# A change to a kernel

A Trainium2 kernel in Tile for eight cores. Each change is traced through the code before it is run; then its result is given, and at the end why.

## The inputs

From the reference program:

~~~python
kernel_name = 'mk_sandwich_d1_jaxref_r4_0dc602'
_drawn_inputs = setup_float32
def setup_float32(seed: int=0):
    np.random.seed(seed)
    _w = jnp.asarray
    def _L0_attn_setup():
        import jax, jax.numpy as jnp
        import numpy as np
        D_MODEL = 256
        NUM_HEADS = 16
        D_K = D_MODEL // NUM_HEADS
        B, S = (4, 512)
        key = jax.random.key(0)
        k1, k2, k3 = jax.random.split(key, 3)
        x = jax.random.normal(k1, (B, S, D_MODEL), dtype=jnp.float32)
        w_qkv = jax.random.normal(k2, (3, NUM_HEADS, D_K, D_MODEL), dtype=jnp.float32) / np.sqrt(D_MODEL)
        w_o = jax.random.normal(k3, (D_MODEL, D_MODEL), dtype=jnp.float32) / np.sqrt(D_MODEL)
        return {'x': x, 'w_qkv': w_qkv, 'w_o': w_o}
    _L0_attn_in = _L0_attn_setup()
    def _L0_ffn_setup():
        import jax, jax.numpy as jnp
        import numpy as np
        D_MODEL, D_FF, RANK = (256, 1024, 64)
        B, S = (4, 1024)
        key = jax.random.key(0)
        ks = jax.random.split(key, 7)
        return {'x': jax.random.normal(ks[0], (B, S, D_MODEL), dtype=jnp.float32), 'U1': jax.random.normal(ks[1], (D_MODEL, RANK), dtype=jnp.float32) * 0.02, 'V1': jax.random.normal(ks[2], (RANK, D_FF), dtype=jnp.float32) * 0.02, 'b1': jnp.zeros((D_FF,), dtype=jnp.float32), 'U2': jax.random.normal(ks[3], (D_FF, RANK), dtype=jnp.float32) * 0.02, 'V2': jax.random.normal(ks[4], (RANK, D_MODEL), dtype=jnp.float32) * 0.02, 'b2': jnp.zeros((D_MODEL,), dtype=jnp.float32)}
    _L0_ffn_in = _L0_ffn_setup()
    _d = {'L0_attn_x': _L0_attn_in['x'], 'L0_attn_w_qkv': _L0_attn_in['w_qkv'], 'L0_attn_w_o': _L0_attn_in['w_o'], 'L0_ffn_U1': _L0_ffn_in['U1'], 'L0_ffn_V1': _L0_ffn_in['V1'], 'L0_ffn_b1': _L0_ffn_in['b1'], 'L0_ffn_U2': _L0_ffn_in['U2'], 'L0_ffn_V2': _L0_ffn_in['V2'], 'L0_ffn_b2': _L0_ffn_in['b2']}
    _x0 = _d['L0_attn_x']
    _d['L0_attn_x'] = jax.random.normal(jax.random.fold_in(jax.random.key(0), 1), (8, 1024, 256), dtype=_x0.dtype)
    del _x0
    return _d
def setup_float32(seed=0):
    import zlib
    import numpy as np
    out = dict(_drawn_inputs(seed))
    spreads = {'L0_ffn_b1': (0.0, 0.1), 'L0_ffn_b2': (0.0, 0.1)}
    factors = {'L0_ffn_U1': 3.59, 'L0_ffn_V1': 3.605}
    for name, (base, spread) in spreads.items():
        noise = np.random.default_rng([zlib.crc32(name.encode()), seed]).standard_normal(out[name].shape)
        drawn = base * np.exp(spread * noise) if base else spread * noise
        out[name] = jnp.asarray(drawn.astype(out[name].dtype))
    for name, factor in factors.items():
        out[name] = (out[name] * factor).astype(out[name].dtype)
    return out
def setup_inputs():
    return {k: jnp.asarray(v).astype(jnp.bfloat16) for k, v in setup_float32(0).items()}
~~~

## The kernel

This version passes the check below.

~~~python
from contextlib import ExitStack
from concourse import mybir
from concourse.libnrt import ArmIdentity
from concourse.kernels.custom_comms.operand import get_peer_info
import concourse.bass as bass
from concourse.masks import make_identity
FP = mybir.dt.float32
BF = mybir.dt.bfloat16
AF = mybir.ActivationFunctionType
ALU = mybir.AluOpType
EPS = 1e-5
NCH = 4
CW = 256
def input_shard_spec():
    return {"L0_attn_x": (("core_a", "core_b", "hbm"), None, None)}
def kernel(tc, ins, outs):
    nc = tc.nc
    out = outs[0]
    x_d = ins["L0_attn_x"][0].rearrange("(c t p) m -> c p t m", c=NCH, p=128)
    wqkv_d = ins["L0_attn_w_qkv"].rearrange("q h k m -> (q h k) m").rearrange("(r p) m -> p r m", p=128)
    with tc.sbuf_pool(name="const", bufs=1) as cp, \
         tc.sbuf_pool(name="work", bufs=2) as wp, \
         tc.sbuf_pool(name="ptp", bufs=8) as ptp, tc.sbuf_pool(name="gsp", bufs=3) as gp_, \
         tc.psum_pool(name="psp", bufs=1) as psp:
        def bank(b, n=1, dt=FP):
            t = psp.tile([128, 512 * n], FP, name=f"bank{b}_{n}", offset=2048 * b)
            return t[:] if dt == FP else t[:].bitcast(dt)
        pair_n = [0]
        def pair():
            pair_n[0] += 1
            return 2 * ((pair_n[0] - 1) % 3)
        def ms(dt=FP):
            return bank(7, 1, dt)
        xs = [cp.tile([128, 2, 256], BF, name=f"x{c}") for c in range(NCH)]
        wq_sb = cp.tile([128, 6, 256], BF, name="wq_sb")
        wo_sb = cp.tile([128, 2, 256], BF, name="wo_sb")
        u1 = cp.tile([128, 2, 64], BF, name="u1")
        v1 = cp.tile([128, 1024], BF, name="v1")
        u2 = cp.tile([128, 8, 64], BF, name="u2")
        v2 = cp.tile([128, 256], BF, name="v2")
        v2c = cp.tile([128, 1, 256], BF, name="v2c")
        nc.sync.dma_start(out=xs[0][:], in_=x_d[0])
        nc.gpsimd.memset(v1[64:128, :], 0.0)
        nc.gpsimd.memset(v2[64:128, :], 0.0)
        nc.scalar.dma_start(out=wq_sb[:], in_=wqkv_d)
        for c in range(1, NCH):
            nc.sync.dma_start(out=xs[c][:], in_=x_d[c])
        nc.sync.dma_start(out=wo_sb[:], in_=ins["L0_attn_w_o"].rearrange("(r p) d -> p r d", p=128))
        nc.sync.dma_start(out=u1[:], in_=ins["L0_ffn_U1"].rearrange("(c p) r -> p c r", p=128))
        nc.sync.dma_start(out=v1[0:64, :], in_=ins["L0_ffn_V1"][:, :])
        nc.sync.dma_start(out=v1[64:65, :], in_=ins["L0_ffn_b1"][:].unsqueeze(0))
        nc.sync.dma_start(out=u2[:], in_=ins["L0_ffn_U2"].rearrange("(c p) r -> p c r", p=128))
        nc.sync.dma_start(out=v2[0:64, :], in_=ins["L0_ffn_V2"][:, :])
        nc.sync.dma_start(out=v2[64:65, :], in_=ins["L0_ffn_b2"][:].unsqueeze(0))
        warm = cp.tile([128, 512], BF, name="warm")
        ident = cp.tile([128, 128], BF, name="ident")
        nhalf = cp.tile([128, 2], FP, name="nhalf")
        par = cp.tile([128, 2], FP, name="par")
        wT = cp.tile([128, 3, 2, 256], BF, name="wT")
        woT = cp.tile([128, 2, 256], BF, name="woT")
        va = cp.tile([128, 8, 16, 17], BF, name="va")
        xT = [cp.tile([128, 2, CW], BF, name=f"xT{c}") for c in range(NCH)]
        qs = [cp.tile([128, 2, CW], BF, name=f"qs{c}") for c in range(NCH)]
        qp2 = [cp.tile([128, 2, 8, CW], BF, name=f"qp{c}") for c in range(2)]
        qp = [qp2[c % 2] for c in range(NCH)]
        kT = [cp.tile([128, 2, CW], BF, name=f"kT{c}") for c in range(NCH)]
        x1 = [cp.tile([128, 2, 256], FP, name=f"x1_{c}") for c in range(NCH)]
        res = [cp.tile([128, 256], BF, name=f"res{i}") for i in range(8)]
        pT1 = [cp.tile([128, CW], BF, name=f"pT1_{c}") for c in range(5)]
        qf = [cp.tile([128, 128], BF, name=f"qf{i}") for i in range(8)]
        every = [cp.tile([128, 8, 256], BF, name=f"ev{i}") for i in range(8)]
        def stats(src, tag, split=False):
            k = len(src)
            st = wp.tile([128, 2, 6], FP, name="st" + tag)
            mv = wp.tile([128, 2, 2], FP, name="mv" + tag)
            rs = wp.tile([128, 2], FP, name="rs" + tag)
            for t in range(k):
                nc.vector.bn_stats(st[:, t, :], src[t])
            def rest():
                for t in range(k):
                    nc.vector.bn_aggr(mv[:, t, :], st[:, t, :])
                ve = wp.tile([128, 2], FP, name="ve" + tag)
                nc.vector.tensor_scalar(ve[:, 0:k], mv[:, 0:k, 1], EPS, None, op0=ALU.add)
                nc.gpsimd.tensor_tensor(rs[:, 0:k], ve[:, 0:k], nhalf[:, 0:k], op=ALU.pow)
                return mv, rs
            return rest if split else rest()
        def ln_T(src, dst, tag, split=False):
            k = len(src)
            if split:
                rest = stats(src, tag, True)
                yield -1
                mv, rs = rest()
            else:
                mv, rs = stats(src, tag)
            yield -2
            xn = wp.tile([128, 2, 256], BF, name="xn" + tag)
            for t in range(k):
                nc.vector.tensor_scalar(xn[:, t, :], src[t], mv[:, t, 0:1], rs[:, t:t + 1],
                                        op0=ALU.subtract, op1=ALU.mult)
            yield 1
            to_T([xn[:, t, :] for t in range(k)], dst)
            yield 2
        def to_T(src, dst):
            k = len(src)
            ps = ms(BF)[:, 0:256 * k].rearrange("p (a q) -> p a q", a=2)
            for mc in range(2):
                for t in range(k):
                    nc.tensor.transpose(ps[:, mc, t * 128:(t + 1) * 128], src[t][:, mc * 128:(mc + 1) * 128], ident[:])
            nc.vector.tensor_copy(dst, ps)
        def wtrans(i):
            ps = bank(pair(), 1, BF)
            for r in range(2):
                for mc in range(2):
                    nc.tensor.transpose(ps[:, mc * 256 + r * 128:mc * 256 + r * 128 + 128],
                                        wq_sb[:, 2 * i + r, mc * 128:(mc + 1) * 128], ident[:])
            dst = wT[:, i, :, :].rearrange("p c d -> p (c d)")
            return lambda: nc.scalar.copy(dst, ps[:, 0:512])
        def pad_op(eng, c, s_, b, T):
            eng.tensor_scalar(qp[c][32 * s_:32 * s_ + 32, T, 2 * s_ + b, :], qs[c][32 * s_:32 * s_ + 32, T, :],
                              par[32 * s_:32 * s_ + 32, b:b + 1], None, op0=ALU.mult)
        def qk_mm(c, qk, T, dst):
            for mc in range(2):
                nc.tensor.matmul(dst, lhsT=wT[:, qk, mc, T * 128:(T + 1) * 128], rhs=xT[c][:, mc, :], start=(mc == 0), stop=(mc == 1))
        def prep0():
            src = [xs[0][:, t, :] for t in range(2)]
            mv, rs = stats(src, "z")
            yield
            xn = wp.tile([128, 2, 256], BF, name="xnz")
            for t in range(2):
                nc.vector.tensor_scalar(xn[:, t, :], src[t], mv[:, t, 0:1], rs[:, t:t + 1], op0=ALU.subtract, op1=ALU.mult)
            yield
            to_T([xn[:, t, :] for t in range(2)], xT[0][:])
            yield
            pb, pk = pair(), pair()
            q0, q1 = bank(pb)[:, 0:256], bank(pb + 1)[:, 0:256]
            k0, k1 = bank(pk)[:, 0:256], bank(pk + 1)[:, 0:256]
            qk_mm(0, 0, 0, q0)
            qk_mm(0, 1, 0, k0)
            qk_mm(0, 0, 1, q1)
            qk_mm(0, 1, 1, k1)
            nc.vector.tensor_copy(qs[0][:, 0, :], q0)
            nc.scalar.copy(kT[0][:, 0, :], k0)
            for j in range(8):
                if j < 6:
                    pad_op(nc.vector, 0, j // 2, j % 2, 0)
                else:
                    nc.scalar.activation(qp[0][96:128, 0, j, :], q0[96:128, :], AF.Copy, scale=par[96:128, j % 2:j % 2 + 1])
            nc.scalar.copy(kT[0][:, 1, :], k1)
            nc.vector.tensor_copy(qs[0][:, 1, :], q1)
            yield
            for j in range(8):
                pad_op(nc.vector, 0, j // 2, j % 2, 1)
                if j == 2:
                    yield
            yield
        def v_gen(c):
            ps = ms().rearrange("p (t d) -> p t d", t=2)
            for t in range(2):
                for mc in range(2):
                    nc.tensor.matmul(ps[:, t, :], lhsT=xT[c][:, mc, t * 128:(t + 1) * 128], rhs=wT[:, 2, mc, :],
                                     start=(mc == 0), stop=(mc == 1))
            nc.vector.tensor_copy(va[:, 2 * c:2 * c + 2, :, 0:16], ps.rearrange("p t (h d) -> p t h d", d=16))
            yield 2
        def prep(c):
            yield from ln_T([xs[c][:, t, :] for t in range(2)], xT[c], "a", c == 1)
            pb = pair()
            ps = [bank(pb + qk).rearrange("p (t q) -> p t q", t=2) for qk in range(2)]
            for T in range(2):
                qk_mm(c, 0, T, ps[0][:, T, :])
            nc.vector.tensor_copy(qs[c][:], ps[0])
            yield 1
            for T in range(2):
                qk_mm(c, 1, T, ps[1][:, T, :])
            nc.vector.tensor_copy(kT[c][:], ps[1])
            yield -1
            while c >= 2 and now[0] + 2 < last_S[2 * c - 3]:
                yield -1
            if c == 1:
                for s_ in range(4):
                    for b in range(2):
                        pad_op(nc.vector, c, s_, b, slice(0, 2))
            else:
                for h in range(8):
                    nc.sync.dma_start(out=qp[c][16 * h:16 * h + 16, :, h, :], in_=qs[c][16 * h:16 * h + 16, :, :])
            yield 1
            yield from v_gen(c)
        def wo_prep():
            ps = ms(BF)[:, 0:512].rearrange("p (a b) -> p a b", a=2)
            for r in range(2):
                for dc in range(2):
                    nc.tensor.transpose(ps[:, dc, r * 128:(r + 1) * 128], wo_sb[:, r, dc * 128:(dc + 1) * 128], ident[:])
            centre(woT, ps, 128, 2)
            yield 2
        def centre(dst, src, p, k):
            st = wp.tile([128, 2, 6], FP, name="stw")
            mv = wp.tile([128, 2, 2], FP, name="mvw")
            for j in range(k):
                nc.vector.bn_stats(st[0:p, j, :], src[:, j, :])
            for j in range(k):
                nc.vector.bn_aggr(mv[0:p, j, :], st[0:p, j, :])
            for j in range(k):
                nc.vector.tensor_scalar(dst[:, j, :], src[:, j, :], mv[0:p, j, 0:1], None, op0=ALU.subtract)
        def v2_prep():
            centre(v2c, v2[:].unsqueeze(1), 128, 1)
            yield 1
        units = [(0, 0, 0), (1, 0, 1), (1, 0, 0), (0, 1, 0), (1, 1, 1), (1, 1, 0)]
        for i in range(2, 8):
            units += [(i, 0, i), (i, 1, i)] + [(i, T, kb) for T in range(2) for kb in range(i)]
        N = len(units)
        a_order = [0, 3, 1, 2, 4, 5] + list(range(6, N))
        first_of, last_of, last_S = {}, {}, {}
        for n in a_order:
            first_of.setdefault(units[n][0], n)
            last_of[units[n][0]] = n
            last_S[units[n][0]] = max(n, last_S.get(units[n][0], 0))
        pieces = [(0, 1), (2, 3), (4, 5), (6,), (7,)]
        piece_of = {i: k for k, p in enumerate(pieces) for i in p}
        st_sc, st_pt, st_av, st_at = {}, {}, {}, {}
        def S(n):
            i, T, kb = units[n]
            sc = bank(pair(), 2).rearrange("p (h q) -> p h q", h=8)
            st_sc[n] = sc
            kk = kT[kb // 2][:, T, (kb % 2) * 128:(kb % 2) * 128 + 128]
            for b in range(2):
                nc.tensor.matmul(sc[:, 4 * b:4 * b + 4, :], lhsT=kk, rhs=qp[i // 2][:, T, 4 * b:4 * b + 4, (i % 2) * 128:(i % 2) * 128 + 128],
                                 start=True, stop=True)
        def E(n):
            i, T, kb = units[n]
            sc = st_sc.pop(n)
            pt = ptp.tile([128, 8, 128], BF, name="pt")
            st_pt[n] = pt
            nc.scalar.activation(pt[:], sc, AF.Exp, scale=0.25)
            if kb == i:
                nc.gpsimd.affine_select(out=pt[:], in_=pt[:], pattern=[[0, 8], [1, 128]],
                                        base=0, channel_multiplier=-1, compare_op=ALU.is_ge, fill=0.0)
        def A(n):
            i, T, kb = units[n]
            pt = st_pt.pop(n)
            first, last = n == first_of[i], n == last_of[i]
            if first:
                st_av[i] = bank(6)[:, 0:272].rearrange("p (h d) -> p h d", d=17)
            av = st_av[i]
            for hh in range(8):
                nc.tensor.matmul(av[:, T * 8 + hh, :], lhsT=pt[:, hh, :], rhs=va[:, kb, T * 8 + hh, :],
                                 start=(first and hh == 0), stop=last, skip_group_check=True)
            if last:
                p = piece_of[i]
                t = pieces[p].index(i)
                if t == 0:
                    st_at[p] = wp.tile([128, 2, 256], BF, name=f"at{p}")
                rc = wp.tile([128, 16], FP, name="rc")
                nc.vector.reciprocal(rc[:], av[:, :, 16])
                nc.vector.tensor_tensor(st_at[p][:, t, :].rearrange("p (h d) -> p h d", d=16), av[:, :, 0:16],
                                        rc[:].unsqueeze(2).to_broadcast([128, 16, 16]), op=ALU.mult)
                if t == len(pieces[p]) - 1:
                    add(post(p), 0 if p == 4 else 2)
        def tok(tile_list, p):
            return [tile_list[i // 2][:, i % 2, :] for i in pieces[p]]
        def post(p):
            k = len(pieces[p])
            W = 128 * k
            at = st_at[p]
            nc.gpsimd.memset(pT1[p][64:128, 0:W], 1.0)
            for i in pieces[p]:
                nc.gpsimd.memset(qf[i][64:128, :], 1.0)
            aT = wp.tile([128, 2, CW], BF, name="aT")
            to_T([at[:, t, :] for t in range(k)], aT[:, :, 0:W])
            yield 2
            ps = ms().rearrange("p (t m) -> p t m", t=2)
            for t in range(k):
                for dc in range(2):
                    nc.tensor.matmul(ps[:, t, :], lhsT=aT[:, dc, t * 128:(t + 1) * 128], rhs=woT[:, dc, :],
                                     start=(dc == 0), stop=(dc == 1))
            mv, rs = stats([ps[:, t, :] for t in range(k)], "b")
            yield ("hold", -2)
            xr, x1r = tok(xs, p), tok(x1, p)
            for t in range(k):
                nc.vector.scalar_tensor_tensor(x1r[t], ps[:, t, :], rs[:, t:t + 1], xr[t], op0=ALU.mult, op1=ALU.add)
            yield -1
            hT = wp.tile([128, 2, CW], BF, name="hT")
            yield from ln_T(x1r, hT[:, :, 0:W], "c")
            pp = ms()[0:64, 0:W]
            for mc in range(2):
                nc.tensor.matmul(pp, lhsT=u1[:, mc, :], rhs=hT[:, mc, 0:W], start=(mc == 0), stop=(mc == 1))
            nc.vector.tensor_copy(pT1[p][0:64, 0:W], pp)
            yield 1
        gst, fst = {}, {}
        def H(i):
            ph = bank(pairH(i), 2)
            p = piece_of[i]
            o = 128 * pieces[p].index(i)
            for f in range(8):
                nc.tensor.matmul(ph[:, f * 128:(f + 1) * 128], lhsT=v1[:, f * 128:(f + 1) * 128], rhs=pT1[p][:, o:o + 128], start=True, stop=True)
            fst[i] = ph
        def G(i):
            gst[i] = gp_.tile([128, 8, 128], BF, name="gs")
            nc.scalar.activation(gst[i][:], fst[i].rearrange("p (f q) -> p f q", f=8), AF.Gelu_apprx_tanh)
        def Q(i):
            pq = bank(6)[0:64, 0:128]
            for f in range(8):
                nc.tensor.matmul(pq, lhsT=u2[:, f, :], rhs=gst[i][:, f, :], start=(f == 0), stop=(f == 7))
            nc.vector.tensor_copy(qf[i][0:64, :], pq)
        def F(i):
            ps = bank(hp[2] + i % 2)[:, 0:256]
            nc.tensor.matmul(ps, lhsT=qf[i][:], rhs=v2c[:, 0, :], start=True, stop=True)
            fst[i] = ps, stats([ps], f"d{i % 2}")[1]
        def O(i):
            ps, rs = fst[i]
            nc.vector.scalar_tensor_tensor(res[i][:], ps, rs[:, 0:1], x1[i // 2][:, i % 2, :], op0=ALU.mult, op1=ALU.add)
            send(i)
        def pairH(i):
            return hp[i % 2]
        bg = []
        now = [0]
        held = []
        def add(gen, d=0, front=False, pe=True):
            e = [now[0] + d, gen, pe]
            bg.insert(0, e) if front else bg.append(e)
            return e
        def advance(e):
            try:
                r = next(e[1])
            except StopIteration:
                if e in bg:
                    bg.remove(e)
                return False
            if isinstance(r, tuple):
                held.append(e)
                r = r[1]
            e[0] = now[0] + abs(r)
            e[2] = r > 0
            return True
        def step(force=False, pe=True):
            for e in held or list(bg):
                if force or e[0] <= now[0] and (pe or not e[2]):
                    if e in held:
                        held.remove(e)
                    if advance(e):
                        return
        def finish(e):
            while held:
                advance(held.pop())
            while advance(e):
                while held:
                    advance(held.pop())
        with ExitStack() as tail, tc.manual_schedule(engines={mybir.EngineType.PE, mybir.EngineType.Activation, mybir.EngineType.DVE, mybir.EngineType.Pool}):
            nc.vector.memset(warm[:], 0.0)
            make_identity(nc, ident[:])
            nc.gpsimd.memset(nhalf[:], -0.5)
            nc.vector.memset(qp[0][:, 0, :, :], 0.0)
            nc.gpsimd.memset(qp[0][:, 1, :, :], 0.0)
            wps = bank(6)
            def heat(k):
                for _ in range(k):
                    nc.tensor.matmul(wps, lhsT=warm[:, 0:128], rhs=warm[:], start=True, stop=True)
            heat(9)
            nc.vector.tensor_reduce(par[:], ident[:].rearrange("p (s b d) -> p b s d", b=2, d=16), op=ALU.add, axis=mybir.AxisListType.XY)
            p0 = prep0()
            next(p0)
            wt = [wtrans(i) for i in range(3)]
            wt[0]()
            wt[1]()
            next(p0)
            pe = {1: add(prep(1), 0, False, False)}
            step(True)
            next(p0)
            step(True)
            heat(2)
            next(p0)
            wt[2]()
            step(True)
            S(0)
            nc.gpsimd.memset(qp[1][:, 0, :, :], 0.0)
            next(p0)
            step(True)
            next(p0)
            nc.gpsimd.memset(va[:, :, :, 16:17], 1.0)
            nc.gpsimd.memset(qp[1][:, 1, :, :], 0.0)
            S(1)
            step(True)
            nxt = 0
            ready_av = 0
            for n in range(N):
                now[0] = n
                if n + 2 < N:
                    i2 = units[n + 2][0]
                    if n + 2 >= 6 and n + 2 == first_of[i2] and i2 % 2 == 0:
                        finish(pe[i2 // 2])
                    S(n + 2)
                E(n)
                for _ in range(2):
                    if nxt < N:
                        m = a_order[nxt]
                        i, T, kb = units[m]
                        if n < m + (3 if kb == i else 2) or (m == first_of[i] and n < ready_av):
                            break
                        A(m)
                        nxt += 1
                        if m == last_of[i]:
                            ready_av = n + 2
                if n == 3:
                    pe[2] = add(prep(2), 0, True, False)
                if n == 8:
                    add(wo_prep(), 0, True)
                if n == 44:
                    add(v2_prep(), 0, False, False)
                if n == 18:
                    pe[3] = add(prep(3), 0, True, False)
                if n == 0:
                    step(True)
                    step(True)
                    add(v_gen(0), 0, True)
                elif n == 1:
                    step(True)
                elif n >= 4:
                    step(pe=n % 2 == 0 or n >= 42)
            cc = tail.enter_context(tc.collective(replica_groups=[list(range(8))], shared_outs=[e[:] for e in every], sems=8))
            od = out.rearrange("r (i p) m -> i p r m", p=128)
            home = {ArmIdentity(k, n=128).logical: ArmIdentity(k, n=128).pa for k in range(128)}
            def send(i):
                for arm in tc.SwitchCoreId([mybir.EngineType.Pool, mybir.EngineType.SP], n=128):
                    rank = arm.logical % 8
                    base = arm.logical - rank
                    if rank != 0:
                        to = get_peer_info(arm.pa, home[base])
                        cc.remote_dma(every[i][:, rank, :], res[i][:], remote_sem=cc.sems[i], pid=to.peer_pid,
                                      routing_id=to.peer_routing_id, dma_engine_mask=to.peer_dma_mask)
                    else:
                        if i == 0:
                            cc.wait_entry_barrier(synchronizes=[])
                        inc = sum(bin(get_peer_info(home[base + r], arm.pa).peer_dma_mask).count("1") for r in range(1, 8))
                        cc.wait_inc(cc.sems[i], inc, acquire=[every[i][:]])
                        nc.sync.dma_start(out=od[i][:, 1:8, :], in_=every[i][:, 1:8, :])
                        nc.sync.dma_start(out=od[i][:, 0, :], in_=res[i][:])
            while bg:
                step(True)
            hp = [pair(), pair(), pair()]
            def heat2(k):
                ps = bank(hp[2])
                for _ in range(k):
                    nc.tensor.matmul(ps, lhsT=warm[:, 0:128], rhs=warm[:], start=True, stop=True)
            H(0)
            while nxt < N - 1:
                A(a_order[nxt])
                nxt += 1
            H(1)
            A(a_order[nxt])
            heat2(4)
            chain = bg.pop()[1]
            next(chain)
            heat2(2)
            for i in range(7):
                G(i)
                if i in (0, 2, 4, 5, 6):
                    next(chain)
                if i < 1:
                    heat2(2)
                Q(i)
                if i < 5:
                    H(i + 2)
                if i >= 1:
                    O(i - 1)
                F(i)
            for _ in chain:
                pass
            H(7)
            G(7)
            O(6)
            Q(7)
            F(7)
            O(7)
~~~

## The check

Each version is built for the chip and then run in the instruction-level simulator with its race detector on. The run must end, and the outputs must be finite and agree with the reference within bounds. A version can fail by a data race, a semaphore race, a deadlock, NaN or inf, wrong values, a read of memory that it has not written, or a refusal by the build. The simulator fills memory that was never written with NaN and refuses most reads of bytes that still belong to an earlier tile. Tile gives a tile its slot at its first write; tiles of one tag take their slots in the order in which the code first writes them, while other ready work may be reordered; a deadlock over slots is found when the kernel is built.

## Change 1, to the kernel above

~~~diff
--- before.py
+++ after.py
@@ -8,8 +8,11 @@
 BF = mybir.dt.bfloat16
 AF = mybir.ActivationFunctionType
 ALU = mybir.AluOpType
+AX = mybir.AxisListType
 EPS = 1e-5
+SAFE = 4 * 60.0
 NCH = 4
+ENG = [mybir.EngineType.PE, mybir.EngineType.Activation, mybir.EngineType.DVE, mybir.EngineType.Pool]
 CW = 256
 def input_shard_spec():
     return {"L0_attn_x": (("core_a", "core_b", "hbm"), None, None)}
@@ -56,6 +59,9 @@
         ident = cp.tile([128, 128], BF, name="ident")
         nhalf = cp.tile([128, 2], FP, name="nhalf")
         par = cp.tile([128, 2], FP, name="par")
+        ind = cp.tile([128, 8], FP, name="ind")
+        big = cp.tile([128, NCH, 2, 2], FP, name="big")
+        flag = cp.tile([1, 1], mybir.dt.int32, name="flag")
         wT = cp.tile([128, 3, 2, 256], BF, name="wT")
         woT = cp.tile([128, 2, 256], BF, name="woT")
         va = cp.tile([128, 8, 16, 17], BF, name="va")
@@ -67,6 +73,10 @@
         x1 = [cp.tile([128, 2, 256], FP, name=f"x1_{c}") for c in range(NCH)]
         res = [cp.tile([128, 256], BF, name=f"res{i}") for i in range(8)]
         pT1 = [cp.tile([128, CW], BF, name=f"pT1_{c}") for c in range(5)]
+        low = cp.tile([128, 128], FP, name="low")
+        lowT = cp.tile([128, 128], FP, name="lowT")
+        identf = cp.tile([128, 128], FP, name="identf")
+        ones8 = cp.tile([8, 128], FP, name="ones8")
         qf = [cp.tile([128, 128], BF, name=f"qf{i}") for i in range(8)]
         every = [cp.tile([128, 8, 256], BF, name=f"ev{i}") for i in range(8)]
         def stats(src, tag, split=False):
@@ -173,6 +183,7 @@
                 qk_mm(c, 1, T, ps[1][:, T, :])
             nc.vector.tensor_copy(kT[c][:], ps[1])
             yield -1
+            largest(c)
             while c >= 2 and now[0] + 2 < last_S[2 * c - 3]:
                 yield -1
             if c == 1:
@@ -184,6 +195,81 @@
                     nc.sync.dma_start(out=qp[c][16 * h:16 * h + 16, :, h, :], in_=qs[c][16 * h:16 * h + 16, :, :])
             yield 1
             yield from v_gen(c)
+        def largest(c):
+            for j, t in enumerate((qs[c], kT[c])):
+                nc.vector.tensor_reduce(big[:, c, j, :], t[:], op=ALU.max, axis=AX.X, apply_absolute_value=True)
+        def guard():
+            bm = wp.tile([128, 2, 2], FP, name="bm")
+            pr = wp.tile([128, 2], FP, name="pr")
+            nc.vector.tensor_reduce(bm[:], big[:].rearrange("p c j t -> p j t c"), op=ALU.max, axis=AX.X)
+            nc.vector.tensor_tensor(pr[:], bm[:, 0, :], bm[:, 1, :], op=ALU.mult)
+            ps = ms()[0:1, 0:16]
+            for T in range(2):
+                nc.tensor.matmul(ps[:, 8 * T:8 * T + 8], lhsT=pr[:, T:T + 1], rhs=ind[:], start=True, stop=True)
+            tb = wp.tile([1, 1], FP, name="tb")
+            nc.vector.tensor_reduce(tb[:], ps, op=ALU.max, axis=AX.X)
+            nc.vector.tensor_scalar(flag[:], tb[:], SAFE, None, op0=ALU.is_gt)
+            yield 2
+        def exact(i):
+            c, o = i // 2, 128 * (i % 2)
+            if i % 2 == 0:
+                for T in range(2):
+                    nc.vector.tensor_tensor(qp[c][:, T, :, :], qs[c][:, T, :].unsqueeze(1).to_broadcast([128, 8, CW]),
+                                            ind[:].unsqueeze(2).to_broadcast([128, 8, CW]), op=ALU.mult)
+            mx = wp.tile([128, 16], FP, name="mx")
+            for T in range(2):
+                for h in range(8):
+                    sc = bank(hp[2], 2)
+                    for kb in range(i + 1):
+                        nc.tensor.matmul(sc[:, kb * 128:kb * 128 + 128], lhsT=qp[c][:, T, h, o:o + 128],
+                                         rhs=kT[kb // 2][:, T, (kb % 2) * 128:(kb % 2) * 128 + 128], start=True, stop=True)
+                    nc.vector.tensor_tensor(sc[:, i * 128:i * 128 + 128], sc[:, i * 128:i * 128 + 128], low[:], op=ALU.add)
+                    nc.vector.tensor_reduce(mx[:, T * 8 + h:T * 8 + h + 1], sc[:, 0:i * 128 + 128], op=ALU.max, axis=AX.X, negate=True)
+            mps = ms()[0:8, 0:256].rearrange("p (t q) -> p t q", t=2)
+            for T in range(2):
+                nc.tensor.transpose(mps[:, T, :], mx[:, 8 * T:8 * T + 8], identf[:])
+            mp = wp.tile([8, 2, 8, 128], FP, name="mp")
+            for T in range(2):
+                nc.vector.tensor_tensor(mp[:, T, :, :], mps[:, T, :].unsqueeze(1).to_broadcast([8, 8, 128]),
+                                        identf[0:8, 0:8].unsqueeze(2).to_broadcast([8, 8, 128]), op=ALU.mult)
+            av = bank(6)[:, 0:272].rearrange("p (h d) -> p h d", d=17)
+            for T in range(2):
+                for kb in range(i + 1):
+                    sc = bank(hp[2], 2).rearrange("p (h q) -> p h q", h=8)
+                    for b in range(2):
+                        nc.tensor.matmul(sc[:, 4 * b:4 * b + 4, :], lhsT=kT[kb // 2][:, T, (kb % 2) * 128:(kb % 2) * 128 + 128],
+                                         rhs=qp[c][:, T, 4 * b:4 * b + 4, o:o + 128], start=True, stop=False)
+                        nc.tensor.matmul(sc[:, 4 * b:4 * b + 4, :], lhsT=ones8[:], rhs=mp[:, T, 4 * b:4 * b + 4, :], start=False, stop=True)
+                    pt = ptp.tile([128, 8, 128], BF, name="pt")
+                    if kb == i:
+                        nc.vector.tensor_tensor(sc, sc, lowT[:].unsqueeze(1).to_broadcast([128, 8, 128]), op=ALU.add)
+                    nc.scalar.activation(pt[:], sc, AF.Exp, scale=0.25)
+                    for hh in range(8):
+                        nc.tensor.matmul(av[:, T * 8 + hh, :], lhsT=pt[:, hh, :], rhs=va[:, kb, T * 8 + hh, :],
+                                         start=(T == 0 and kb == 0 and hh == 0), stop=(T == 1 and kb == i), skip_group_check=True)
+            normalise(i, av)
+        def fallback():
+            nc.gpsimd.memset(low[:], 0.0)
+            nc.gpsimd.affine_select(out=lowT[:], in_=low[:], pattern=[[1, 128]], base=0, channel_multiplier=-1,
+                                    compare_op=ALU.is_ge, fill=-1e30)
+            nc.gpsimd.affine_select(out=low[:], in_=low[:], pattern=[[-1, 128]], base=0, channel_multiplier=1,
+                                    compare_op=ALU.is_ge, fill=-1e30)
+            nc.gpsimd.memset(ones8[:], 1.0)
+            make_identity(nc, identf[:])
+            for i in range(8):
+                exact(i)
+            for p in range(4):
+                for _ in post(p):
+                    pass
+            for i in range(2):
+                H(i, fst[i])
+        def normalise(i, av):
+            p = piece_of[i]
+            t = pieces[p].index(i)
+            rc = wp.tile([128, 16], FP, name="rc")
+            nc.vector.reciprocal(rc[:], av[:, :, 16])
+            nc.vector.tensor_tensor(st_at[p][:, t, :].rearrange("p (h d) -> p h d", d=16), av[:, :, 0:16],
+                                    rc[:].unsqueeze(2).to_broadcast([128, 16, 16]), op=ALU.mult)
         def wo_prep():
             ps = ms(BF)[:, 0:512].rearrange("p (a b) -> p a b", a=2)
             for r in range(2):
@@ -247,11 +333,8 @@
                 p = piece_of[i]
                 t = pieces[p].index(i)
                 if t == 0:
-                    st_at[p] = wp.tile([128, 2, 256], BF, name=f"at{p}")
-                rc = wp.tile([128, 16], FP, name="rc")
-                nc.vector.reciprocal(rc[:], av[:, :, 16])
-                nc.vector.tensor_tensor(st_at[p][:, t, :].rearrange("p (h d) -> p h d", d=16), av[:, :, 0:16],
-                                        rc[:].unsqueeze(2).to_broadcast([128, 16, 16]), op=ALU.mult)
+                    st_at[p] = cp.tile([128, 2, 256], BF, name=f"at{p}")
+                normalise(i, av)
                 if t == len(pieces[p]) - 1:
                     add(post(p), 0 if p == 4 else 2)
         def tok(tile_list, p):
@@ -285,8 +368,8 @@
             nc.vector.tensor_copy(pT1[p][0:64, 0:W], pp)
             yield 1
         gst, fst = {}, {}
-        def H(i):
-            ph = bank(pairH(i), 2)
+        def H(i, ph=None):
+            ph = bank(pairH(i), 2) if ph is None else ph
             p = piece_of[i]
             o = 128 * pieces[p].index(i)
             for f in range(8):
@@ -343,7 +426,7 @@
             while advance(e):
                 while held:
                     advance(held.pop())
-        with ExitStack() as tail, tc.manual_schedule(engines={mybir.EngineType.PE, mybir.EngineType.Activation, mybir.EngineType.DVE, mybir.EngineType.Pool}):
+        with ExitStack() as tail, tc.manual_schedule(engines=set(ENG)):
             nc.vector.memset(warm[:], 0.0)
             make_identity(nc, ident[:])
             nc.gpsimd.memset(nhalf[:], -0.5)
@@ -354,7 +437,8 @@
                 for _ in range(k):
                     nc.tensor.matmul(wps, lhsT=warm[:, 0:128], rhs=warm[:], start=True, stop=True)
             heat(9)
-            nc.vector.tensor_reduce(par[:], ident[:].rearrange("p (s b d) -> p b s d", b=2, d=16), op=ALU.add, axis=mybir.AxisListType.XY)
+            nc.vector.tensor_reduce(par[:], ident[:].rearrange("p (s b d) -> p b s d", b=2, d=16), op=ALU.add, axis=AX.XY)
+            nc.vector.tensor_reduce(ind[:], ident[:].rearrange("p (h d) -> p h d", d=16), op=ALU.add, axis=AX.X)
             p0 = prep0()
             next(p0)
             wt = [wtrans(i) for i in range(3)]
@@ -402,6 +486,13 @@
                     pe[2] = add(prep(2), 0, True, False)
                 if n == 8:
                     add(wo_prep(), 0, True)
+                if n == 4:
+                    largest(0)
+                if n == 46:
+                    gd = add(guard(), 0, True)
+                if n == 54:
+                    finish(gd)
+                    unsafe = nc.values_load(flag[:], engines=ENG, min_val=0, max_val=1)
                 if n == 44:
                     add(v2_prep(), 0, False, False)
                 if n == 18:
@@ -447,6 +538,8 @@
             A(a_order[nxt])
             heat2(4)
             chain = bg.pop()[1]
+            with tc.If(unsafe > 0, preferred_fallthrough_block=False):
+                fallback()
             next(chain)
             heat2(2)
             for i in range(7):
~~~

### Trace

1. Hunks in order.
 - Constants `AX`, `SAFE = 240`, `ENG` (PE, Activation, DVE, Pool).
 - New const tiles `ind` [128,8], `big` [128,4,2,2], `flag` [1,1] int32.
 - New const tiles `low`, `lowT`, `identf` [128,128] and `ones8` [8,128], all fp32.
 - `prep(c)` calls `largest(c)` after `kT[c]` is copied.
 - New functions `largest`, `guard` (bank 7), `exact` (banks of `hp[2]`, 6 and 7), `fallback`, `normalise`.
 - `A`: `at{p}` moves from `wp` to `cp`; its division moves into `normalise`.
 - `H` takes an optional PSUM view.
 - The start computes `ind`; the loop calls `largest(0)` at n=4, adds `guard` at 46, finishes it and loads `unsafe` at 54.
 - The tail puts `fallback()` under `tc.If(unsafe > 0, ...)` before the first `next(chain)`.

2. `ind`: the source `ident` is viewed "p (h d) -> p h d" with d=16 and reduced on X, giving [128,8]. Row 0 yields 1 in column 0; row 37 yields 1 in column 2; row 127 in column 7. `make_identity` wrote `ident` earlier in code, and the neighbouring `par` reduction reads the same tile. The destination matches the shape.

3. Is every part of `big` written before `guard` reads it? Unit counts are 6, then 6, 8, 10, 12, 14, 16, so N=72. Units of i=4 start at 20, of i=6 at 42, of i=7 at 56. `finish(pe[c])` runs for i2=2 at n+2=6 (n=4), i2=4 at n=18, i2=6 at n=40. For pe[3], added at n=18, `finish` at n=40 exhausts `prep(3)`, so `largest(3)` has been emitted. For pe[1], its first use is at S(1), and it is finished no later than the other preps in the drained list.

4. Correction to step 3: `finish(pe[i2 // 2])` at n=4 has i2=2, hence pe[1]; at n=18 pe[2]; at n=40 pe[3]. `pe[1]` is thus closed at n=4. `largest(0)` is at n=4, and `qs[0]`, `kT[0]` were written whole in `prep0` (both T halves). Each call reduces [128,2,256] to `big[:, c, j, :]` = [128,2]; four c and two j cover all 16 columns. All are DVE writes followed by a DVE read, with Tile adding the semaphores.

5. `guard` arithmetic. "p c j t -> p j t c" reduces c, giving `bm` [128,2,2]. `pr` is the product of columns, [128,2]. Matmul `lhsT=pr[:, T:T + 1]`, `rhs=ind[:]`, K=128, M=1, N=8, both fp32, into `ps[:, 8T:8T+8]`. Does the second `start=True` spoil the first result? It clears written-bits over the bank but not data, as the Trainium skill's PSUM page says, and nothing accumulates afterwards. `tb` reads 16 written columns; `flag` gets 0 or 1 in SBUF as int32. DVE reads one PSUM input only. Closed.

6. Could `guard` take bank 7 from a half-used tile? It has no yield between its matmuls and its reduction. The one holder of bank 7 across a yield is `post`, through `("hold", -2)`; `step` iterates `held or list(bg)` and `finish` empties `held` first. At n=46 `guard` sits at the front; if already exhausted by 54, `advance` meets StopIteration and tests `if e in bg`. `unsafe` is then bound, since 54 < 72, and it is loaded on the four engines whose instructions appear in the body.

7. Is the branch taken? q and k columns have about unit spread, and the largest of 1024 absolute values is about 3.5. The sum over 16 rows is about 16·12 = 190, with a spread near 7; across 128 heads the top is about 210. The limit is 240, so the fast path is expected, and it computes what the former kernel computed. The body must still build and be right.

8. `exact(i)` for i=0, 3, 7. `qp[c]` is rebuilt only when i is even, for c=i//2, both T; i=3 uses chunk 1 rebuilt at i=2, and i=4 rewrites the shared `qp2[0]` after chunk 0 is done. Scores: `sc` 1024 fp32 over two banks; for i=7 kb=7 ends at 1024, and each 128-wide output stays inside a bank. The diagonal gets `low`: q − k ≥ 0 kept, else −1e30. The reduction covers 128·(i+1) columns, exactly those written; `mx` has all 16 columns filled. Does any reading go past what was written? At i=0 only columns 0 to 127 are read.

9. Subtracting the maxima. `mx[:, 8T:8T+8]` [128,8] is transposed to [8,128] fp32 in bank 7, then multiplied by `identf[0:8, 0:8]` into `mp` [8,2,8,128]. One input is PSUM, one SBUF, both starting at partition 0. `ones8` with `mp[:, T, 4b:4b+4, :]` is K=8, M=128, N=512, one bank, accumulating after `start=True, stop=False` over the same bank. The column sum selects −max for head h. `lowT` then masks q < k for the transposed layout, followed by `Exp` with 0.25. The av start flag is set only for T=0, kb=0, hh=0, so other columns find cleared bits and overwrite.

10. Live PSUM at the branch: `fst[0]` and `fst[1]` in `hp[0]` and `hp[1]`; `exact` uses `hp[2]`, 6 and 7, all idle after `A(a_order[nxt])` and `heat2(4)`. `H(i, fst[i])` rewrites those same views from the redone `pT1[0]`, before `G`. `post(0..3)` redoes `x1` and `pT1`; `post(4)` is the unstarted `chain` and reads the new `at4`. No DMA lies in the body, and no send has been issued. `at4` lives in `cp` under its own name, so no `wp` slot is recycled beneath it.

11. Space: `mp` is 8 KiB in two slots, the constants about 2 KiB, and `at` falls from 10 to 5 KiB. Growth is small against a total near 155 KiB of about 208.

12. Operand legality: `affine_select` and memsets on Pool touch SBUF only; all PSUM edits are on DVE with fp32 output; matmul pairs agree in dtype. How the conditional treats SP, which holds no value of `unsafe`, is not printed; the body has nothing for SP, and the Trainium skill does not say more.

13. Weighing: no fault was found. The riskiest new access is the fallback's rewrite of `fst[0]` and `fst[1]` inside the branch while `G` reads them outside; `H(i, fst[i])` reuses the live views, and Tile orders both sides. The remaining risk is the builder's handling of the branch inside the collective. Forecast: it should pass.

Verdict before the run: it passes the check (chance of passing: 77 in 100).

### Result

The version passed the check.

## Why change 1 passed

A near version deadlocked:

~~~text
concourse.bass_interp.DeadlockException: Deadlock detected!
Tile bank4_2_1703 (needed by I-1704, InstMatmult from kernel.py::224) is waiting for a slot of tag 'offset=8192 bytes=4096 bufs=1 align_bytes=32' of pool 'psp' (bufs=1); all of that tag's slots are held by bank4_2_1644.
If the tiles on a line above must be live at the same time, raise bufs= for their tag or give some of them another tag.
If tiles on the same bytes must be live at the same time, give one of them other bytes, for example with offset= or a larger ring window.
[cut]
~~~

From that version to this one:

~~~diff
--- before.py
+++ after.py
@@ -220,5 +220,5 @@
             for T in range(2):
                 for h in range(8):
-                    sc = bank(pair(), 2)
+                    sc = bank(hp[2], 2)
                     for kb in range(i + 1):
                         nc.tensor.matmul(sc[:, kb * 128:kb * 128 + 128], lhsT=qp[c][:, T, h, o:o + 128],
@@ -236,5 +236,5 @@
             for T in range(2):
                 for kb in range(i + 1):
-                    sc = bank(pair(), 2).rearrange("p (h q) -> p h q", h=8)
+                    sc = bank(hp[2], 2).rearrange("p (h q) -> p h q", h=8)
                     for b in range(2):
                         nc.tensor.matmul(sc[:, 4 * b:4 * b + 4, :], lhsT=kT[kb // 2][:, T, (kb % 2) * 128:(kb % 2) * 128 + 128],
@@ -490,6 +490,7 @@
                     largest(0)
                 if n == 46:
-                    add(guard(), 0)
+                    gd = add(guard(), 0, True)
                 if n == 54:
+                    finish(gd)
                     unsafe = nc.values_load(flag[:], engines=ENG, min_val=0, max_val=1)
                 if n == 44:
~~~

The fallback is built whether or not the flag is set, and it stands between `H(0)`, `H(1)` and the `G` calls that read their results. So `fst[0]` and `fst[1]` must stay live across it.

Before `hp` is formed, `pair()` is called 80 times: 2 in `prep0`, 3 in `wtrans`, 3 in `prep`, 72 in `S`. Calls 81 to 83 give `hp = [4, 0, 2]`, so `H(0)` holds banks 4 and 5, and `H(1)` holds 0 and 1.

In the near version `exact` took its scores from `bank(pair(), 2)`. Call 84 returns 4 again. The message agrees: bank4_2_1703, needed by I-1704, a matmul of `exact`, waits for offset 8192 with bufs=1, held by bank4_2_1644. The holder is the tile of `H(0)`, the last two-bank tile at bank 4 that the code writes before `exact`; its last reader `G(0)` is written after the branch. The message states the rule: one slot, and its holder still live.

`sc = bank(hp[2], 2)` in both loops of `exact` uses banks 2 and 3: the one-bank `heat2` tile in bank 2 has no reader, and the tile of `S(71)`, the last over both banks, was read by `E(71)` before the branch. `H(i, fst[i])` then refills the live views without asking for a slot. Whether the branch was taken is not printed; by the estimate of 210 against 240 likely not, so the fallback's arithmetic counts as not run.

On a chip. No chip run of this version is shown, and a pass in the simulator leaves that open.

The trace in hindsight. Step 10 decided it: it named `fst[0]` and `fst[1]` as live in `hp[0]` and `hp[1]`, and `hp[2]`, 6 and 7 as idle. That is the separation whose absence deadlocked the near version.

Step 3 is false in "For pe[1], its first use is at S(1)". Unit 1 is (1, 0, 1), which reads `qp[0]` and `kT[0]`; chunk 1 is first read at unit 6, after `finish(pe[1])` at n=4. Step 4 gave the right finish but left those words standing.

The pass settles that the build accepts the branch inside the collective, the doubt of steps 12 and 13, which rested on unprinted builder behaviour. The range in step 7 is an estimate, and the pass does not show that `exact` computes right values.

To carry over. When a conditional body is inserted between the write of a single-slot PSUM tile and its last reader, list the tiles live across it and work out which banks any rotating chooser will hand the body. The untaken body still needs its slots when the kernel is built.
